# A change to a kernel

A Trainium2 kernel in raw Bass. Each change is traced through the code before it is run; then its result is given, and at the end why.

## The inputs

The reference program's inputs, by name, type and shape:

~~~text
x: float32 [8, 256, 512]
ctx_2048: float32 [8, 256, 512]
g_xattn: float32 [1]
g_ffn: float32 [1]
L0_xattn_Wq: float32 [256, 256]
L0_xattn_bq: float32 [256]
L0_xattn_Wk: float32 [256, 256]
L0_xattn_bk: float32 [256]
L0_xattn_Wv: float32 [256, 256]
L0_xattn_bv: float32 [256]
L0_xattn_Wo: float32 [256, 256]
L0_xattn_bo: float32 [256]
L0_ffn_gate_w: float32 [12, 512]
L0_ffn_w1: float32 [12, 320, 512]
L0_ffn_w2: float32 [12, 512, 320]
L0_ffn_w3: float32 [12, 320, 512]
~~~

## The kernel

This version passes the check below. Parts that the changes do not touch are left out, as marked.

~~~python
from contextlib import ExitStack
import concourse.bass as bass
from concourse import mybir
ALU = mybir.AluOpType
ACT = mybir.ActivationFunctionType
AX_X = mybir.AxisListType.X
F32 = mybir.dt.float32
F16 = mybir.dt.float16
I32 = mybir.dt.int32
U32 = mybir.dt.uint32
U16 = mybir.dt.uint16
P = 128
EPS = 1e-5
class At:
    def __init__(self, i, mul, add):
        self.i, self.mul, self.add = i, mul, add
    def value(self, k=1, c=0):
        if self.i is None:
            return k * self.add + c
        return self.i * (k * self.mul) + (k * self.add + c)
    def before(self, n):
        return At(self.i, self.mul, self.add - n)
def wait(eng, sem, at, k, c=0, alone=None):
    if at.i is None and k * at.add + c <= 0:
        return
    assert k * at.add + c > 0, "a wait against nothing in a loop's first round"
    value = at.value(k, c)
    if alone is not None and at.i is not None:
        value = eng.to_reg(value)
        eng.wait_ge(alone, 1)
    eng.wait_ge(sem, value)
class Signals:
    def __init__(self, sem):
# ... lines 34 to 39 left out
        self.c_free = sem("c_free")
# ... lines 41 to 45 left out
        self.pv = sem("pv")
        self.os = sem("os")
        self.zl = sem("zl")
        self.rz = sem("rz")
        self.zst = sem("zst")
        self.oz = sem("oz")
        self.on = sem("on")
        self.xb = sem("xb")
        self.outst = sem("outst")
        self.x2h, self.x2l = sem("x2h"), sem("x2l")
        self.xnst = sem("xnst")
        self.ok = sem("ok")
        self.raw = sem("raw")
        self.top = sem("top")
        self.turned = sem("turned")
# ... lines 61 to 63 left out
def flamingo_kernel(nc, x, ctx_in, g_xattn, g_ffn, WqT, bq, WkT, bk, WvT, bv, WoT, bo, gateT, wall, out):
    B, C, T = x.shape
    H, DK = 16, C // 16
    CT, TT = C // P, T // P
    NE = gateT.shape[1]
    WCOL = wall.shape[2]
    FT = 3
    F = (WCOL - FT * T) // (2 * TT)
    assert -(-F // P) == FT
    FL = F - (FT - 1) * P
    TOP = 2
    TOK = B * C
    NT = TOK // P
    TILES = (TOP * TOK + NE * (P - 1)) // P
    SCALE = DK ** -0.5
    ZW = H * T // P
    G = H // 2
    SHIFT = 64.0
    PARTS = 3
    GROUPS, GH = H // 4, 4
    RING = 4
    UM = H * TT // 2
    Z_LEAST, Z_MOST = 1e-20, 1e30
    LO = 2048.0
    TR = 4
    EB = 4
    W2 = TT * 2 * F
    WS, HS = 256.0, 16.0
    WQ = WCOL // 4
    q_dram = nc.dram_tensor("q_parts", [2, C, T], F16).ap()
    k_dram = nc.dram_tensor("k_parts", [2, C, T], F16).ap()
    z_dram = nc.dram_tensor("inverse_sums", [GH, GROUPS, T], F32).ap()
    shift_dram = nc.dram_tensor("shift_rows", [H, T], F16).ap()
    xn_dram = nc.dram_tensor("tokens_normed", [TOK, 2 * T], F16).ap()
    w_dram = nc.dram_tensor("weight_parts", [NE, P, 2, WCOL], F16).ap()
# ... lines 99 to 102 left out
    with top:
        def sb(name, shape, dt=F32, stack=top):
            return stack.enter_context(nc.sbuf_tensor(name, shape, dt))
        def sem(name):
            return top.enter_context(nc.semaphore(name))
# ... lines 108 to 114 left out
        logits = sb("logits", [P, NT * NE])
# ... lines 116 to 120 left out
        maxima = sb("maxima", [P, H * TT])
        shift_t = sb("shift_t", [H * TT, P], F16)
        neg_half = sb("neg_half", [P, CT])
        att = ExitStack()
        ctx_sb = [sb(f"ctx{i}", [P, CT, T], F32, att) for i in range(2)]
        xn = sb("xn", [P, CT, T], F32, att)
        qf = sb("qf", [P, CT, T], F32, att)
        kf = sb("kf", [P, CT, T], F32, att)
        qs = sb("qs", [P, 2, CT, T], F16, att)
        ks = sb("ks", [P, 2, CT, T], F16, att)
        Q = [sb(f"Q{i}", [P, G, T], F16, att) for i in range(2)]
        K = [sb(f"K{i}", [P, G, T], F16, att) for i in range(2)]
        V = [sb(f"V{i}", [P, TT, H, 2 * DK], F32, att) for i in range(2)]
        prob = sb("prob", [P, RING, 2 * T], F32, att)
        osum = [sb(f"osum{i}", [P, GROUPS, T], F32, att) for i in range(2)]
        oc = sb("oc", [P, CT, T], F32, att)
        zc = sb("zc", [P, CT, T], F32, att)
        zl = sb("zl", [P, ZW], F32, att)
        zr = sb("zr", [P, ZW], F32, att)
# ... lines 140 to 156 left out
        veps2 = sb("veps2", [P, CT], F32, att)
        rstd2 = sb("rstd2", [P, CT], F32, att)
        att.close()
        top8 = sb("top8", [P, NT, 8])
        idx8 = sb("idx8", [P, NT, 8], U32)
        idxf = sb("idxf", [P, TOP, NT])
        dl = sb("dl", [P, NT])
        el = sb("el", [P, NT])
        el1 = sb("el1", [P, NT])
        cw = sb("cw", [P, TOP, NT])
        cwg = sb("cwg", [P, TOP, NT])
        iota_i = sb("iota_i", [P, P], I32)
        iota_f = sb("iota_f", [P, P])
        tok_i = sb("tok_i", [P, TOP * NT], I32)
        tok_f = sb("tok_f", [P, TOP * NT])
        onehot = sb("onehot", [P, TOP, NT, NE])
        picks = sb("picks", [P, NT, NE])
        count_et = sb("count_et", [P, NE * NT])
        keep_et = sb("keep_et", [P, NE * NT])
        upto_et = sb("upto_et", [P, NE * NT])
        prev_et = sb("prev_et", [P, NE * NT])
        tot_f = sb("tot_f", [P, NE])
# ... lines 179 to 189 left out
        til_f = sb("til_f", [P, TOP * NT])
        row_f = sb("row_f", [P, TOP * NT])
        row_hot = sb("row_hot", [P, TOP * NT, P], F16)
        til_tok = sb("til_tok", [P, TOP * NT, 4, TILES], F16)
        w_hi = sb("w_hi", [P, TOP * NT], F16)
        w_rest = sb("w_rest", [P, TOP * NT])
        w_lo = sb("w_lo", [P, TOP * NT], F16)
        slot_tok = sb("slot_tok", [P, TILES], U32)
        slot_out = sb("slot_out", [P, TILES], U32)
        slot_w = sb("slot_w", [P, TILES])
        slot_pad = sb("slot_pad", [P, TILES])
        spare = sb("spare", [P, 2])
# ... lines 202 to 204 left out
        eb_i = sb("eb_i", [P, TILES], I32)
        eo_i = sb("eo_i", [P, TILES], I32)
        table = sb("table", [P, 2 * TILES + NE], U16)
        W = sb("W", [P, EB * 2 * WCOL], F16)
        xg = [sb(f"xg{i}", [P, 2 * T], F16) for i in range(TR)]
        xT = [sb(f"xT{i}", [P, 2 * TT, P], F16) for i in range(2)]
        act1 = [sb(f"act1_{i}", [P, F]) for i in range(2)]
# ... lines 212 to 215 left out
        S = [top.enter_context(nc.psum_tensor(f"S{i}", [P, 2 * T], F32)) for i in range(2)]
        O = [top.enter_context(nc.psum_tensor(f"O{i}", [P, T], F32)) for i in range(2)]
        MA = top.enter_context(nc.psum_tensor("MA", [P, T], F32))
        MC = top.enter_context(nc.psum_tensor("MC", [P, T], F32))
# ... lines 220 to 233 left out
        s_done = sem("s_done")
        def both_runs(eng, attention):
            attention(eng, fast, False)
            eng.wait_ge(s_bad, 1)
            with eng.If(eng.value_load(bad[0:1, 0:1], min_val=0, max_val=1) > 0):
                attention(eng, slow, True)
        NCONST = 4 + 3 + 1 + 2 + 1
        s_const = sem("s_const")
        s_pool_c = sem("s_pool_c")
        s_init = sem("s_init")
        s_bias = sem("s_bias")
        s_tanh = sem("s_tanh")
        s_bog = sem("s_bog")
        s_vone = sem("s_vone")
        A_USES = {n: k for k, n in enumerate(("k0", "k1", "q0", "q1", "v0", "v1"))}
        C_USES = {n: k for k, n in enumerate(("o0", "o1", "t0", "t1", "lg", "lt"))}
        NA, NCU = len(A_USES), len(C_USES)
        EXTRA = {2: "k0", 4: "k1", 5: "q0", 7: "q1", 8: "o0", 9: "v0", 10: "o1", 11: "v1", 12: "t0", 13: "t1",
                 14: "lg", 15: "lt"}
        ON_AT, XN2_AT = 7, 11
        VS = GROUPS * TT
        def quarters(t):
            if t.i is None and t.add == 0:
                steps, experts = (3, 6, 9, 12, 13, 14, 15, 15), (0, 1)
            elif t.i is None and t.add == B:
                steps, experts = (0, 2, 4, 6, 8, 10, 12, 14), (NE - 3, NE - 2)
            elif t.i is None and t.add == B + 1:
                steps, experts = (0, 0, 1, 1), (NE - 1,)
            else:
                steps, experts = (0, 3, 6, 9), (t.before(-1),)
            experts = [e if isinstance(e, At) else At(None, 0, e) for e in experts]
            return [(v, experts[n // 4], n % 4) for n, v in enumerate(steps)]
        def slots(eng, slot):
            slot(eng, At(None, 0, 0), 0, True, False, False)
            slot(eng, At(None, 0, 1), 1, True, True, False)
            with eng.Fori(0, (B - 2) // 2) as i:
                slot(eng, At(i, 2, 2), 0, True, True, True)
                slot(eng, At(i, 2, 3), 1, True, True, True)
            slot(eng, At(None, 0, B), 0, False, True, True)
            slot(eng, At(None, 0, B + 1), 1, False, False, True)
        s_r = sem("s_r")
        s_wexp = sem("s_wexp")
        s_rank = sem("s_rank")
        s_tab = sem("s_tab")
        s_tok = sem("s_tok")
        s_table = sem("s_table")
        s_w = [sem(f"s_w{i}") for i in range(EB)]
        s_wr = sem("s_wr")
        s_wf = [sem(f"s_wf{i}") for i in range(2)]
        s_whi, s_wlo = sem("s_whi"), sem("s_wlo")
        s_wst = [sem(f"s_wst{i}") for i in range(2)]
# ... lines 285 to 294 left out
        s_y = sem("s_y")
        s_yo = sem("s_yo")
        def tiles(eng, step):
            first = TR - 1
            rounds = (TILES - first - 1) // TR
            for n in range(first):
                step(eng, At(None, 0, n), n)
            with eng.Fori(0, rounds) as i:
                for n in range(first, first + TR):
                    step(eng, At(i, TR, n), n)
            for n in range(first + rounds * TR, TILES):
                step(eng, At(None, 0, n), n)
        s_add = sem("s_add")
        s_stored = sem("s_stored")
        s_spare = sem("s_spare")
        ranks, hots = [0], [0]
        block = top.enter_context(nc.Block())
        @block.sync
        def _(sp):
# ... lines 314 to 321 left out
            def attention(sp, g, guard):
                sp.sem_inc(g.oz, 16)
                sp.sem_inc(g.xnst, 16)
                def load_batch(b, par):
                    sp.dma_start(res[:, bass.ds(b.value(CT * T), CT * T)].rearrange("p (m t) -> p m t", m=CT),
                                 x_v[bass.ds(b.value(), 1)].rearrange("b p m t -> p (b m) t")).then_inc(g.xc, 16)
                    sp.dma_start(ctx_sb[par][:, :, :],
                                 c_v[bass.ds(b.value(), 1)].rearrange("b p m t -> p (b m) t")).then_inc(g.xc, 16)
                def slot(sp, t, par, a, b_, c):
# ... lines 331 to 345 left out
                    if c:
                        bc = t.before(2)
                        wait(sp, g.os, bc, GROUPS, GROUPS, s_bog)
                        wait(sp, g.on, bc, 1, 1)
                        for j in range(GH):
                            sp.dma_start(zl[32 * j:32 * (j + 1), :], osum[par][2 * DK * j + DK:2 * DK * j + DK + 1, :, :])\
                                .then_inc(g.zl, 16)
                        for half in range(2):
                            for j in range(GH):
                                dst0 = 64 * half + DK * j
                                src = osum[par][2 * DK * j:2 * DK * j + DK, half::2, :]
                                sp.dma_start(oc[dst0:dst0 + DK, :, :], src).then_inc(g.oz, 16)
                        wait(sp, g.rz, bc, 1, 1)
                        sp.dma_start(z_dram.rearrange("j g t -> (j g t)").rearrange("(p n) -> p n", p=P), zr[:, :])\
                            .then_inc(g.zst, 16)
                        wait(sp, g.zst, bc, 16, 16)
                        for half in range(2):
                            for j in range(GH):
# ... lines 364 to 394 left out
            sp.sem_inc(s_stored, 1)
            sp.wait_ge(s_pool_c, 5)
            for n in range(TT):
                sp.dma_start(out[TOK:TOK + P, n * P:(n + 1) * P], ones[:, :]).then_inc(s_spare, 16)
            sp.wait_ge(s_done, 2)
            for n in range(2):
                sp.wait_ge(s_wst[n], 16 * 2 * NE)
            for e in range(NE):
                if e == EB:
                    sp.wait_ge(s_table, 1)
                if e >= EB:
                    end = sp.value_load(table[0:1, 2 * TILES + e - EB:2 * TILES + e - EB + 1], min_val=1,
                                        max_val=TILES + 1)
                    sp.wait_ge(s_y, end)
                sp.dma_start(W[:, (e % EB) * 2 * WCOL:(e % EB + 1) * 2 * WCOL],
                             w_dram[e].rearrange("p h n -> p (h n)")).then_inc(s_wr, 16)
                sp.wait_ge(s_wr, 16 * (e + 1))
        @block.gpsimd
        def _(pool):
            pool.memset(ident[:, :], 0.0).then_inc(s_pool_c, 1)
            pool.memset(ones[:, :], 1.0).then_inc(s_pool_c, 1)
            pool.memset(neg_half[:, :], -0.5).then_inc(s_pool_c, 1)
            pool.wait_ge(s_pool_c, 3)
            pool.affine_select(out=ident[:, :], in_=ident[:, :], compare_op=ALU.not_equal, fill=1.0, base=0,
                               pattern=[[-1, P]], channel_multiplier=1).then_inc(s_pool_c, 1)
            pool.affine_select(out=below[:, :], in_=ones[:, :], compare_op=ALU.is_gt, fill=0.0, base=0,
                               pattern=[[1, P]], channel_multiplier=-1).then_inc(s_pool_c, 1)
            pool.wait_ge(s_pool_c, 5)
            pool.tensor_copy(ident16[:, :], ident[:, :]).then_inc(s_vone, 1)
            for i in range(2):
                pool.memset(V[i][:, :, :, DK:2 * DK], 1.0).then_inc(s_vone, 1)
            def attention(pool, g, guard):
                def slot(pool, t, par, a, b_, c):
                    if a:
                        pool.wait_ge(s_pool_c, 5)
                        wait(pool, g.mv, t, CT, CT, s_pool_c)
                        pool.tensor_scalar(veps[:, :], mv[:, :, 1], EPS, None, ALU.add).then_inc(g.veps, 1)
                        wait(pool, g.veps, t, 1, 1)
                        pool.tensor_tensor(rstd[:, :], veps[:, :], neg_half[:, :], ALU.pow).then_inc(g.rstd, 1)
                        for f, parts, hi, lo in ((kf, ks, g.kh, g.kl), (qf, qs, g.qh, g.ql)):
                            wait(pool, hi, t, 1, 1)
                            pool.tensor_tensor(parts[:, 1], f[:, :, :], parts[:, 0], ALU.subtract).then_inc(lo, 1)
                    if c:
                        bc = t.before(2)
                        wait(pool, g.mv2, bc, CT, CT, s_pool_c)
                        pool.tensor_scalar(veps2[:, :], mv2[:, :, 1], EPS, None, ALU.add).then_inc(g.veps2, 1)
                        wait(pool, g.veps2, bc, 1, 1)
                        pool.tensor_tensor(rstd2[:, :], veps2[:, :], neg_half[:, :], ALU.pow).then_inc(g.rstd2, 1)
                        wait(pool, g.x2h, bc, 1, 1)
                        pool.tensor_tensor(xs2[:, 1], xn2[:, :, :], xs2[:, 0], ALU.subtract).then_inc(g.x2l, 1)
                slots(pool, slot)
            both_runs(pool, attention)
            pool.wait_ge(s_done, 2)
            pool.iota(iota_i[:, :], pattern=[[1, P]], base=0, channel_multiplier=0).then_inc(s_pool_c, 1)
            pool.iota(tok_i[:, :], pattern=[[0, TOP], [P, NT]], base=0, channel_multiplier=1).then_inc(s_pool_c, 1)
            pool.memset(keep_et[:, :], 1.0).then_inc(s_pool_c, 1)
            pool.wait_ge(s_pool_c, 8)
            pool.tensor_copy(iota_f[:, :], iota_i[:, :]).then_inc(s_pool_c, 1)
            pool.tensor_copy(tok_f[:, :], tok_i[:, :]).then_inc(s_pool_c, 1)
            pool.memset(keep_et[:, ::NT], 0.0).then_inc(s_pool_c, 1)
            pool.wait_ge(s_tok, 3)
            def gather(j):
                if j >= TR:
                    pool.wait_ge(s_xt, j - TR + 1)
                pool.indirect_dma_start(out=xg[j % TR][:, :], out_offset=None, in_=xn_dram[:, :],
                                        in_offset=bass.IndirectOffsetOnAxis(ap=slot_tok[:, j:j + 1], axis=0))\
                    .then_inc(s_xg[j % TR], 16)
# ... lines 462 to 477 left out
        def _(act):
# ... lines 479 to 486 left out
            def attention(act, g, guard):
                def load_quarter(e, c):
                    act.dma_start(wf[c % 2][:, :], wall[bass.ds(e.value(), 1), :, c * WQ:(c + 1) * WQ]
                                  .rearrange("e p n -> p (e n)")).then_inc(s_wf[c % 2], 16)
                def store_quarter(e, c):
                    wait(act, s_wlo, e, 4, c + 1, s_bias)
                    act.dma_start(w_dram[bass.ds(e.value(), 1), :, :, c * WQ:(c + 1) * WQ]
                                  .rearrange("e p h n -> p (e h) n"), wp[c % 2][:, :, :]).then_inc(s_wst[c % 2], 16)
                    e, c = (e, c + 2) if c < 2 else (e.before(-1), c - 2)
                    if e.i is not None or e.add < NE:
                        load_quarter(e, c)
                if not guard:
                    for n in range(2):
                        load_quarter(At(None, 0, 0), n)
                def slot(act, t, par, a, b_, c):
                    splits = [] if guard else quarters(t)
                    if not b_:
                        for _, e, c in splits:
                            store_quarter(e, c)
                        return
                    b = t.before(1)
                    for u in range(2 * VS):
                        wait(act, g.full, b, 2 * VS, u + 1)
                        wait(act, g.pv, b, VS, u // 2 - RING // 2 + 1)
                        act.activation(prob[:, u % RING, :], S[u % 2][:, :], ACT.Exp, scale=SCALE).then_inc(g.exp, 1)
                        for v, e, c in splits:
                            if u == 2 * min(v + 2, VS - 1) + 1:
                                store_quarter(e, c)
                slots(act, slot)
            both_runs(act, attention)
            act.wait_ge(s_wexp, 1)
            act.activation(el[:, :], dl[:, :], ACT.Exp).then_inc(s_wexp, 1)
            def gate_tile(act, j, n):
                wait(act, s_h, j, 1, 1)
                if n >= 2:
                    wait(act, s_hh, j, 1, -1)
                act.activation(act1[n % 2][:, :], h1_ps, ACT.Silu, scale=1.0 / WS).then_inc(s_silu, 1)
            def hi_part(act, j, n):
                wait(act, s_hh, j, 1, 1)
                if n >= 2:
                    wait(act, s_ht, j, 1, -1)
                act.activation(hs[n % 2][:, 0:F], hh[n % 2][:, :], ACT.Copy).then_inc(s_hi, 1)
            def weigh(act, j, n):
                wait(act, s_y, j, 1, 2)
                if n >= TR:
                    wait(act, s_add, j, 16, 16 - 16 * TR)
                act.activation(yo[n % TR][:, :], y_ps[:, :], ACT.Copy, scale=slot_w[:, bass.ds(j.value(), 1)])\
                    .then_inc(s_yo, 1)
            def step(act, j, n):
                gate_tile(act, j, n)
                hi_part(act, j, n)
                if n >= 1:
                    weigh(act, j.before(1), n - 1)
# ... lines 540 to 543 left out
        def _(dve):
# ... lines 545 to 547 left out
            dve.wait_ge(s_tanh, 1)
            dve.tensor_scalar(bog_c, bo_c, tg_c[:, 0:1], None, ALU.mult).then_inc(s_bog, 1)
            dve.wait_ge(s_bog, 1)
            def attention(dve, g, guard):
                dve.sem_inc(g.c_free, 1)
                dve.sem_inc(g.on, 1)
                if not guard:
                    dve.memset(ok[:, :], 1.0).then_inc(g.ok, 1)
                def rest(b, m, n=1):
                    return res[:, bass.ds(b.value(CT * T, m * T), n * T)]
                def split_quarter(e, c):
                    wait(dve, s_wf[c % 2], e, 16 * 2, 16 * (c // 2 + 1), s_tanh)
                    wait(dve, s_wst[c % 2], e, 16 * 2, 16 * (c // 2), s_tanh)
                    dve.tensor_scalar(wp[c % 2][:, 0], wf[c % 2][:, :], WS, None, ALU.mult).then_inc(s_whi, 1)
                    wait(dve, s_whi, e, 4, c + 1)
                    dve.scalar_tensor_tensor(out=wp[c % 2][:, 1], in0=wf[c % 2][:, :], scalar=WS,
                                             in1=wp[c % 2][:, 0], op0=ALU.mult, op1=ALU.subtract).then_inc(s_wlo, 1)
                def slot(dve, t, par, a, b_, c):
                    bb, bc = t.before(1), t.before(2)
                    if b_ and guard:
# ... lines 568 to 573 left out
                        wait(dve, g.turned, bb, 1, 1)
                        wait(dve, g.shst, bb, 16)
                        dve.tensor_scalar(shift_t[:, :], O[0][0:H * TT, 0:P], -1.0 / SHIFT, None, ALU.mult)\
                            .then_inc(g.shift, 1)
                    if c:
                        for m in range(CT):
                            dve.tensor_scalar(rest(bc, m), rest(bc, m), bog_c[:, m:m + 1], None, ALU.add)\
                                .then_inc(g.xb, 1)
                    splits = [] if guard else quarters(t)
                    for v, e, n in splits:
                        if v == 0:
                            split_quarter(e, n)
                    if c:
                        wait(dve, g.zl, bc, 16 * GH, 16 * GH)
                        if not guard:
                            for n, (bound, op) in enumerate(((Z_LEAST, ALU.is_ge), (Z_MOST, ALU.is_le))):
                                wait(dve, g.ok, bc, 2, 1 + n)
# ... lines 591 to 600 left out
                    for v in range(VS):
# ... lines 602 to 605 left out
                        if a and v == 1:
                            wait(dve, g.rstd, t, 1, 1)
                            wait(dve, g.a_full, t, NA)
                            for m in range(CT):
                                dve.tensor_scalar(xn[:, m, :], rest(t, m), mv[:, m, 0:1], rstd[:, m:m + 1],
                                                  ALU.subtract, ALU.mult).then_inc(g.xn, 1)
                        if c and v == ON_AT:
                            wait(dve, g.oz, bc, 16 * 16, 16 * 16 + 16)
                            dve.tensor_tensor(on[:, :, :], oc[:, :, :], zc[:, :, :], ALU.mult).then_inc(g.on, 1)
                        if a and what in A_USES:
                            wait(dve, g.a_full, t, NA, A_USES[what] + 1)
# ... lines 617 to 665 left out
                        if b_ and v % TT == TT - 1:
                            g4 = v // TT
                            wait(dve, g.pv, bb, VS, v + 1)
                            wait(dve, g.oz, bb, 16 * 16, 16 - 16 * 16)
                            dve.tensor_copy(osum[1 - par][:, g4, :], O[g4 % 2][:, :]).then_inc(g.os, 1)
                slots(dve, slot)
                if not guard:
# ... lines 673 to 675 left out
                    dve.wait_ge(s_oksum, 1)
                    dve.tensor_scalar(bad[:, :], MC[:, 0:1], P - 0.5, None, ALU.is_lt).then_inc(s_bad, 1)
                dve.wait_ge(g.xnst, 16 * B + 16)
            both_runs(dve, attention)
            steps = [0]
            def done(ins):
                steps[0] += 1
                ins.then_inc(s_r, 1)
                return steps[0]
            def then(n):
                dve.wait_ge(s_r, n)
            dve.sem_inc(s_done, 1)
            dve.wait_ge(s_done, 2)
            for n in range(NT):
                last = done(dve.max(top8[:, n, :], logits[:, n * NE:(n + 1) * NE]))
            then(last)
            for n in range(NT):
                last = done(dve.max_index(idx8[:, n, :], top8[:, n, :], logits[:, n * NE:(n + 1) * NE]))
            dve.tensor_tensor(dl[:, :], top8[:, :, 1], top8[:, :, 0], ALU.subtract).then_inc(s_wexp, 1)
            then(last)
            last = done(dve.tensor_copy(idxf[:, :, :], idx8[:, :, 0:TOP].rearrange("p n k -> p k n")))
            then(last)
            dve.wait_ge(s_pool_c, 11)
            e_row = iota_f[:, 0:NE].unsqueeze(1).to_broadcast([P, NT, NE])
            for k in range(TOP):
                last = done(dve.tensor_tensor(onehot[:, k], e_row, idxf[:, k].unsqueeze(2).to_broadcast([P, NT, NE]),
# ... lines 702 to 762 left out
            PAIRS = TOP * NT
            last = done(dve.tensor_tensor(til_tok[:, :, 0, :], iota_f[:, 0:TILES].unsqueeze(1).to_broadcast([P, PAIRS, TILES]),
                                          til_f[:, :].unsqueeze(2).to_broadcast([P, PAIRS, TILES]), ALU.is_equal))
            then(last)
            for n, values in enumerate((tok_f, w_hi, w_lo)):
                last = done(dve.tensor_tensor(til_tok[:, :, 1 + n, :], til_tok[:, :, 0, :],
                                              values[:, :].unsqueeze(2).to_broadcast([P, PAIRS, TILES]), ALU.mult))
            last = done(dve.tensor_tensor(row_hot[:, :, :], iota_f[:, :].unsqueeze(1).to_broadcast([P, PAIRS, P]),
                                          row_f[:, :].unsqueeze(2).to_broadcast([P, PAIRS, P]), ALU.is_equal))
            hots[0] = last
            last = done(dve.tensor_tensor(le[:, :, :], endt[:, :].unsqueeze(1).to_broadcast([P, TILES, NE]),
                                          iota_f[:, 0:TILES].unsqueeze(2).to_broadcast([P, TILES, NE]), ALU.is_le))
            then(last)
# ... lines 776 to 785 left out
            last = done(dve.tensor_copy(et_f[:, :], eb_i[:, :]))
            then(last)
            dve.tensor_scalar(table[:, TILES:2 * TILES], et_f[:, :], float(2 * WCOL), None, ALU.mult).then_inc(s_table, 1)
            dve.wait_ge(s_tab, 1)
            tab = MC[:, 0:4 * TILES].rearrange("p (k n) -> p k n", k=4)
            dve.tensor_copy(slot_tok[:, :], tab[:, 1]).then_inc(s_tok, 1)
            last = done(dve.tensor_scalar(slot_pad[:, :], tab[:, 0], spare[:, 0:1], spare[:, 1:2], ALU.mult, ALU.add))
            last = done(dve.tensor_scalar(slot_w[:, :], tab[:, 3], 1.0 / (LO * WS * HS), None, ALU.mult))
            then(last)
            dve.tensor_tensor(slot_out[:, :], tab[:, 1], slot_pad[:, :], ALU.add).then_inc(s_tok, 1)
            dve.scalar_tensor_tensor(out=slot_w[:, :], in0=tab[:, 2], scalar=1.0 / (WS * HS), in1=slot_w[:, :],
                                     op0=ALU.mult, op1=ALU.add).then_inc(s_tok, 1)
            def x_out(dve, j, n):
                wait(dve, s_xt, j, 1, 1)
                if n >= 2:
                    wait(dve, s_h, j, 1, -1)
                dve.tensor_copy(xT[n % 2][:, :, :], xt_ps.rearrange("p (k n) -> p k n", n=P)).then_inc(s_xT, 1)
# ... lines 803 to 824 left out
        def _(pe):
# ... lines 826 to 917 left out
                def slot(pe, t, par, a, b_, c):
                    bb, bc = t.before(1), t.before(2)
                    first = t.i is None and t.add == 1
                    last_b = t.i is None and t.add == B
                    if b_ and guard:
                        row_maxima(bb, 1 - par)
                    if b_ and (first or guard):
                        scores(bb, 1 - par, 0)
                    for v in range(VS):
                        if b_ and v + 1 < VS:
                            scores(bb, 1 - par, v + 1)
                        what = EXTRA.get(v)
                        if a and what in A_USES:
                            project(t, par, what)
                        if c and what in C_USES:
                            output(bc, what)
                        if b_:
                            if v == VS - 1 and not last_b and not guard:
                                scores(t, par, 0)
                            values(bb, 1 - par, v)
# ... lines 938 to 946 left out
            pe.matmul(MA[:, 0:NT * NE], below[:, :], picks[:, :, :].rearrange("p n e -> p (n e)"), start=True, stop=True)
            pe.matmul(MC[:, 0:NT * NE], ones[:, :], picks[:, :, :].rearrange("p n e -> p (n e)"), start=True, stop=True)\
                .then_inc(s_rank, 1)
            pe.wait_ge(s_r, hots[0])
            for n in range(TOP * NT):
                last = pe.matmul(MC[:, 0:4 * TILES], row_hot[:, n, :],
                                 til_tok[:, n, :, :].rearrange("p k n -> p (k n)"), start=(n == 0),
                                 stop=(n == TOP * NT - 1))
            last.then_inc(s_tab, 1)
            pe.wait_ge(s_table, 1)
            pe.sem_inc(s_y, 1)
            def turn_x(j, n):
                pe.wait_ge(s_xg[n % TR], At(j.i, j.mul // TR, j.add // TR).value(16, 16))
                wait(pe, s_xT, j, 1)
                for k in range(2 * TT):
                    last = pe.transpose(xt_ps[:, k * P:(k + 1) * P], xg[n % TR][:, k * P:(k + 1) * P], ident16[:, :])
                last.then_inc(s_xt, 1)
            def weights_of(j):
                landed = pe.value_load(table[0:1, bass.ds(j.value(), 1)], min_val=16, max_val=16 * NE)
                return landed, ((landed - 16) & (16 * (EB - 1))) * (2 * WCOL // 16)
            def hidden(j, par, off):
                for k in range(TT):
                    for xp, wp_ in ((0, 0), (0, 1), (1, 0)):
                        for n, ps in enumerate((h1_ps, h3_ps)):
                            last = pe.matmul(ps, xT[par][:, xp * TT + k, :],
                                             W[:, bass.ds(off + (wp_ * WCOL + (2 * k + n) * F), F)],
                                             start=(k == 0 and (xp, wp_) == (0, 0)),
                                             stop=(k == TT - 1 and (xp, wp_) == (1, 0)))
                last.then_inc(s_h, 1)
            def turn_h(j, par):
                wait(pe, s_lo, j, 1, 1)
                wait(pe, s_hT, j, 2)
                for k in range(FT):
                    n = P if k < FT - 1 else FL
                    for part in range(2):
                        c = part * F + k * P
                        last = pe.transpose(ht_ps[0:n, (2 * k + part) * P:(2 * k + part + 1) * P], hs[par][:, c:c + n],
                                            ident16[:, :])
                last.then_inc(s_ht, 1)
            def down(j, par, off):
                wait(pe, s_hT, j, 2, 2)
                wait(pe, s_yo, j, 1)
                for k in range(FT):
                    n = P if k < FT - 1 else FL
                    for hp, wp_ in ((0, 0), (0, 1), (1, 0)):
                        last = pe.matmul(y_ps[:, :], hT[par][0:n, 2 * k + hp, :],
                                         W[0:n, bass.ds(off + (wp_ * WCOL + W2 + k * T), T)],
                                         start=(k == 0 and (hp, wp_) == (0, 0)),
                                         stop=(k == FT - 1 and (hp, wp_) == (1, 0)))
                last.then_inc(s_y, 1)
# ... lines 997 to 1013 left out
def kernel(**inputs):
# ... lines 1015 to 1019 left out
    NE, F, T = w1.shape
    FT = -(-F // P)
# ... lines 1022 to 1037 left out
    args = [nc.dram_tensor(k, v.shape, mybir.dt.from_np(v.dtype), kind="ExternalInput").ap()
            for k, v in arrays.items()]
    B, C, T = a["x"].shape
    out = nc.dram_tensor("out", [B * C + P, T], F32, kind="ExternalOutput").ap()
# ... lines 1042 to 1045 left out
~~~

## The check

Each version is built for the chip and then run in the instruction-level simulator with its race detector on. The run must end, and the outputs must be finite and agree with the reference within bounds. A version can fail by a data race, a semaphore race, a deadlock, NaN or inf, wrong values, a read of memory that it has not written, or a refusal by the build. The simulator fills memory that was never written with NaN and refuses most reads of bytes that still belong to an earlier tile. The race detector takes semaphore waits and drains, with what follows from them, as order. Queue order serves between TensorE's matmuls and transposes, except in the row-tile case below; on another engine it does not order a compute instruction's write after an earlier compute instruction's read, whatever the distance. It also counts as data races, when nothing orders them, two engines on one PSUM bank and 32-partition quadrant, reads included; two matmuls from different row tiles of one tiling mode into one bank and quadrant; and two Pool instructions in which different Q7 cores both read or both write the same 16 partitions, the cores being counted from each operand's start partition. A wait on an engine's compute instruction covers its earlier compute instructions. Most reads of SBUF or PSUM bytes last written under another tensor's name are refused, padding included.

## Change 1, to the kernel above

~~~diff
--- before.py
+++ after.py
@@ -84,6 +84,7 @@
     RING = 4
     UM = H * TT // 2
     Z_LEAST, Z_MOST = 1e-20, 1e30
+    HOT = TOP * NT // 4
     LO = 2048.0
     TR = 4
     EB = 4
@@ -121,17 +122,24 @@
         maxima = sb("maxima", [P, H * TT])
         shift_t = sb("shift_t", [H * TT, P], F16)
         neg_half = sb("neg_half", [P, CT])
+        top8 = sb("top8", [P, NT, 8])
+        idx8 = sb("idx8", [P, NT, 8], U32)
+        iota_i = sb("iota_i", [P, P], I32)
+        iota_f = sb("iota_f", [P, P])
+        tok_i = sb("tok_i", [P, TOP * NT], I32)
+        tok_f = sb("tok_f", [P, TOP * NT])
+        keep_et = sb("keep_et", [P, NE * NT])
         att = ExitStack()
+        Q = [sb(f"Q{i}", [P, G, T], F16, att) for i in range(2)]
+        K = [sb(f"K{i}", [P, G, T], F16, att) for i in range(2)]
+        V = [sb(f"V{i}", [P, TT, H, 2 * DK], F32, att) for i in range(2)]
+        prob = sb("prob", [P, RING, 2 * T], F32, att)
         ctx_sb = [sb(f"ctx{i}", [P, CT, T], F32, att) for i in range(2)]
         xn = sb("xn", [P, CT, T], F32, att)
         qf = sb("qf", [P, CT, T], F32, att)
         kf = sb("kf", [P, CT, T], F32, att)
         qs = sb("qs", [P, 2, CT, T], F16, att)
         ks = sb("ks", [P, 2, CT, T], F16, att)
-        Q = [sb(f"Q{i}", [P, G, T], F16, att) for i in range(2)]
-        K = [sb(f"K{i}", [P, G, T], F16, att) for i in range(2)]
-        V = [sb(f"V{i}", [P, TT, H, 2 * DK], F32, att) for i in range(2)]
-        prob = sb("prob", [P, RING, 2 * T], F32, att)
         osum = [sb(f"osum{i}", [P, GROUPS, T], F32, att) for i in range(2)]
         oc = sb("oc", [P, CT, T], F32, att)
         zc = sb("zc", [P, CT, T], F32, att)
@@ -157,22 +165,16 @@
         veps2 = sb("veps2", [P, CT], F32, att)
         rstd2 = sb("rstd2", [P, CT], F32, att)
         att.close()
-        top8 = sb("top8", [P, NT, 8])
-        idx8 = sb("idx8", [P, NT, 8], U32)
+        W = sb("W", [P, EB * 2 * WCOL], F16)
         idxf = sb("idxf", [P, TOP, NT])
         dl = sb("dl", [P, NT])
         el = sb("el", [P, NT])
         el1 = sb("el1", [P, NT])
         cw = sb("cw", [P, TOP, NT])
         cwg = sb("cwg", [P, TOP, NT])
-        iota_i = sb("iota_i", [P, P], I32)
-        iota_f = sb("iota_f", [P, P])
-        tok_i = sb("tok_i", [P, TOP * NT], I32)
-        tok_f = sb("tok_f", [P, TOP * NT])
         onehot = sb("onehot", [P, TOP, NT, NE])
         picks = sb("picks", [P, NT, NE])
         count_et = sb("count_et", [P, NE * NT])
-        keep_et = sb("keep_et", [P, NE * NT])
         upto_et = sb("upto_et", [P, NE * NT])
         prev_et = sb("prev_et", [P, NE * NT])
         tot_f = sb("tot_f", [P, NE])
@@ -190,7 +192,8 @@
         til_f = sb("til_f", [P, TOP * NT])
         row_f = sb("row_f", [P, TOP * NT])
         row_hot = sb("row_hot", [P, TOP * NT, P], F16)
-        til_tok = sb("til_tok", [P, TOP * NT, 4, TILES], F16)
+        til_tok = sb("til_tok", [P, TOP * NT, 2, TILES], F16)
+        til_w = sb("til_w", [P, TOP * NT, 2, TILES], F16)
         w_hi = sb("w_hi", [P, TOP * NT], F16)
         w_rest = sb("w_rest", [P, TOP * NT])
         w_lo = sb("w_lo", [P, TOP * NT], F16)
@@ -205,7 +208,6 @@
         eb_i = sb("eb_i", [P, TILES], I32)
         eo_i = sb("eo_i", [P, TILES], I32)
         table = sb("table", [P, 2 * TILES + NE], U16)
-        W = sb("W", [P, EB * 2 * WCOL], F16)
         xg = [sb(f"xg{i}", [P, 2 * T], F16) for i in range(TR)]
         xT = [sb(f"xT{i}", [P, 2 * TT, P], F16) for i in range(2)]
         act1 = [sb(f"act1_{i}", [P, F]) for i in range(2)]
@@ -240,6 +242,8 @@
         NCONST = 4 + 3 + 1 + 2 + 1
         s_const = sem("s_const")
         s_pool_c = sem("s_pool_c")
+        s_num = sem("s_num")
+        s_tilw = sem("s_tilw")
         s_init = sem("s_init")
         s_bias = sem("s_bias")
         s_tanh = sem("s_tanh")
@@ -251,10 +255,11 @@
         EXTRA = {2: "k0", 4: "k1", 5: "q0", 7: "q1", 8: "o0", 9: "v0", 10: "o1", 11: "v1", 12: "t0", 13: "t1",
                  14: "lg", 15: "lt"}
         ON_AT, XN2_AT = 7, 11
+        OZ = 16 * 4 * GH
         VS = GROUPS * TT
         def quarters(t):
             if t.i is None and t.add == 0:
-                steps, experts = (3, 6, 9, 12, 13, 14, 15, 15), (0, 1)
+                steps, experts = (12, 12, 13, 13, 14, 14, 15, 15), (0, 1)
             elif t.i is None and t.add == B:
                 steps, experts = (0, 2, 4, 6, 8, 10, 12, 14), (NE - 3, NE - 2)
             elif t.i is None and t.add == B + 1:
@@ -307,7 +312,7 @@
         s_add = sem("s_add")
         s_stored = sem("s_stored")
         s_spare = sem("s_spare")
-        ranks, hots = [0], [0]
+        ranks, hots, wparts = [0], [], [0]
         block = top.enter_context(nc.Block())
         @block.sync
         def _(sp):
@@ -347,17 +352,16 @@
                         bc = t.before(2)
                         wait(sp, g.os, bc, GROUPS, GROUPS, s_bog)
                         wait(sp, g.on, bc, 1, 1)
-                        for j in range(GH):
-                            sp.dma_start(zl[32 * j:32 * (j + 1), :], osum[par][2 * DK * j + DK:2 * DK * j + DK + 1, :, :])\
-                                .then_inc(g.zl, 16)
+                        sp.dma_start(zl[:, :], osum[par][DK::2 * DK, :, :]).then_inc(g.zl, 16)
                         for half in range(2):
                             for j in range(GH):
+                                if (half, j) == (1, 0):
+                                    wait(sp, g.rz, bc, 1, 1)
+                                    sp.dma_start(z_dram.rearrange("j g t -> (j g t)").rearrange("(p n) -> p n", p=P),
+                                                 zr[:, :]).then_inc(g.zst, 16)
                                 dst0 = 64 * half + DK * j
                                 src = osum[par][2 * DK * j:2 * DK * j + DK, half::2, :]
                                 sp.dma_start(oc[dst0:dst0 + DK, :, :], src).then_inc(g.oz, 16)
-                        wait(sp, g.rz, bc, 1, 1)
-                        sp.dma_start(z_dram.rearrange("j g t -> (j g t)").rearrange("(p n) -> p n", p=P), zr[:, :])\
-                            .then_inc(g.zst, 16)
                         wait(sp, g.zst, bc, 16, 16)
                         for half in range(2):
                             for j in range(GH):
@@ -396,19 +400,15 @@
             sp.wait_ge(s_pool_c, 5)
             for n in range(TT):
                 sp.dma_start(out[TOK:TOK + P, n * P:(n + 1) * P], ones[:, :]).then_inc(s_spare, 16)
-            sp.wait_ge(s_done, 2)
-            for n in range(2):
-                sp.wait_ge(s_wst[n], 16 * 2 * NE)
-            for e in range(NE):
-                if e == EB:
-                    sp.wait_ge(s_table, 1)
-                if e >= EB:
-                    end = sp.value_load(table[0:1, 2 * TILES + e - EB:2 * TILES + e - EB + 1], min_val=1,
-                                        max_val=TILES + 1)
-                    sp.wait_ge(s_y, end)
+            sp.wait_ge(s_table, 1)
+            for e in range(EB, NE):
+                end = sp.value_load(table[0:1, 2 * TILES + e - EB:2 * TILES + e - EB + 1], min_val=1,
+                                    max_val=TILES + 1)
+                sp.wait_ge(s_y, end)
+                sp.wait_ge(s_wr, 16 * e)
                 sp.dma_start(W[:, (e % EB) * 2 * WCOL:(e % EB + 1) * 2 * WCOL],
                              w_dram[e].rearrange("p h n -> p (h n)")).then_inc(s_wr, 16)
-                sp.wait_ge(s_wr, 16 * (e + 1))
+            sp.wait_ge(s_wr, 16 * NE)
         @block.gpsimd
         def _(pool):
             pool.memset(ident[:, :], 0.0).then_inc(s_pool_c, 1)
@@ -423,6 +423,13 @@
             pool.tensor_copy(ident16[:, :], ident[:, :]).then_inc(s_vone, 1)
             for i in range(2):
                 pool.memset(V[i][:, :, :, DK:2 * DK], 1.0).then_inc(s_vone, 1)
+            pool.iota(iota_i[:, :], pattern=[[1, P]], base=0, channel_multiplier=0).then_inc(s_num, 1)
+            pool.iota(tok_i[:, :], pattern=[[0, TOP], [P, NT]], base=0, channel_multiplier=1).then_inc(s_num, 1)
+            pool.memset(keep_et[:, :], 1.0).then_inc(s_num, 1)
+            pool.wait_ge(s_num, 3)
+            pool.tensor_copy(iota_f[:, :], iota_i[:, :]).then_inc(s_num, 1)
+            pool.tensor_copy(tok_f[:, :], tok_i[:, :]).then_inc(s_num, 1)
+            pool.memset(keep_et[:, ::NT], 0.0).then_inc(s_num, 1)
             def attention(pool, g, guard):
                 def slot(pool, t, par, a, b_, c):
                     if a:
@@ -444,14 +451,11 @@
                         pool.tensor_tensor(xs2[:, 1], xn2[:, :, :], xs2[:, 0], ALU.subtract).then_inc(g.x2l, 1)
                 slots(pool, slot)
             both_runs(pool, attention)
-            pool.wait_ge(s_done, 2)
-            pool.iota(iota_i[:, :], pattern=[[1, P]], base=0, channel_multiplier=0).then_inc(s_pool_c, 1)
-            pool.iota(tok_i[:, :], pattern=[[0, TOP], [P, NT]], base=0, channel_multiplier=1).then_inc(s_pool_c, 1)
-            pool.memset(keep_et[:, :], 1.0).then_inc(s_pool_c, 1)
-            pool.wait_ge(s_pool_c, 8)
-            pool.tensor_copy(iota_f[:, :], iota_i[:, :]).then_inc(s_pool_c, 1)
-            pool.tensor_copy(tok_f[:, :], tok_i[:, :]).then_inc(s_pool_c, 1)
-            pool.memset(keep_et[:, ::NT], 0.0).then_inc(s_pool_c, 1)
+            pool.wait_ge(s_r, wparts[0])
+            for n, values in enumerate((w_hi, w_lo)):
+                pool.tensor_tensor(til_w[:, :, n, :], til_tok[:, :, 0, :],
+                                   values[:, :].unsqueeze(2).to_broadcast([P, TOP * NT, TILES]), ALU.mult)\
+                    .then_inc(s_tilw, 1)
             pool.wait_ge(s_tok, 3)
             def gather(j):
                 if j >= TR:
@@ -513,7 +517,16 @@
                             if u == 2 * min(v + 2, VS - 1) + 1:
                                 store_quarter(e, c)
                 slots(act, slot)
+                act.wait_ge(g.pv, B * VS)
+                act.wait_ge(g.oz, OZ * B + 16)
             both_runs(act, attention)
+            for n in range(2):
+                act.wait_ge(s_wst[n], 16 * 2 * NE)
+            for e in range(EB):
+                if e >= 1:
+                    act.wait_ge(s_wr, 16 * e)
+                act.dma_start(W[:, e * 2 * WCOL:(e + 1) * 2 * WCOL], w_dram[e].rearrange("p h n -> p (h n)"))\
+                    .then_inc(s_wr, 16)
             act.wait_ge(s_wexp, 1)
             act.activation(el[:, :], dl[:, :], ACT.Exp).then_inc(s_wexp, 1)
             def gate_tile(act, j, n):
@@ -548,6 +561,20 @@
             dve.wait_ge(s_tanh, 1)
             dve.tensor_scalar(bog_c, bo_c, tg_c[:, 0:1], None, ALU.mult).then_inc(s_bog, 1)
             dve.wait_ge(s_bog, 1)
+            steps = [0]
+            def done(ins):
+                steps[0] += 1
+                ins.then_inc(s_r, 1)
+                return steps[0]
+            def then(n):
+                dve.wait_ge(s_r, n)
+            def best(n0, n1):
+                for n in range(n0, n1):
+                    last = done(dve.max(top8[:, n, :], logits[:, n * NE:(n + 1) * NE]))
+                then(last)
+                for n in range(n0, n1):
+                    last = done(dve.max_index(idx8[:, n, :], top8[:, n, :], logits[:, n * NE:(n + 1) * NE]))
+                return last
             def attention(dve, g, guard):
                 dve.sem_inc(g.c_free, 1)
                 dve.sem_inc(g.on, 1)
@@ -575,6 +602,8 @@
                         wait(dve, g.shst, bb, 16)
                         dve.tensor_scalar(shift_t[:, :], O[0][0:H * TT, 0:P], -1.0 / SHIFT, None, ALU.mult)\
                             .then_inc(g.shift, 1)
+                    if not (a or b_):
+                        best(0, NT - CT)
                     if c:
                         for m in range(CT):
                             dve.tensor_scalar(rest(bc, m), rest(bc, m), bog_c[:, m:m + 1], None, ALU.add)\
@@ -584,7 +613,7 @@
                         if v == 0:
                             split_quarter(e, n)
                     if c:
-                        wait(dve, g.zl, bc, 16 * GH, 16 * GH)
+                        wait(dve, g.zl, bc, 16, 16)
                         if not guard:
                             for n, (bound, op) in enumerate(((Z_LEAST, ALU.is_ge), (Z_MOST, ALU.is_le))):
                                 wait(dve, g.ok, bc, 2, 1 + n)
@@ -610,7 +639,7 @@
                                 dve.tensor_scalar(xn[:, m, :], rest(t, m), mv[:, m, 0:1], rstd[:, m:m + 1],
                                                   ALU.subtract, ALU.mult).then_inc(g.xn, 1)
                         if c and v == ON_AT:
-                            wait(dve, g.oz, bc, 16 * 16, 16 * 16 + 16)
+                            wait(dve, g.oz, bc, OZ, OZ + 16)
                             dve.tensor_tensor(on[:, :, :], oc[:, :, :], zc[:, :, :], ALU.mult).then_inc(g.on, 1)
                         if a and what in A_USES:
                             wait(dve, g.a_full, t, NA, A_USES[what] + 1)
@@ -666,7 +695,7 @@
                         if b_ and v % TT == TT - 1:
                             g4 = v // TT
                             wait(dve, g.pv, bb, VS, v + 1)
-                            wait(dve, g.oz, bb, 16 * 16, 16 - 16 * 16)
+                            wait(dve, g.oz, bb, OZ, 16 - OZ)
                             dve.tensor_copy(osum[1 - par][:, g4, :], O[g4 % 2][:, :]).then_inc(g.os, 1)
                 slots(dve, slot)
                 if not guard:
@@ -677,25 +706,14 @@
                     dve.tensor_scalar(bad[:, :], MC[:, 0:1], P - 0.5, None, ALU.is_lt).then_inc(s_bad, 1)
                 dve.wait_ge(g.xnst, 16 * B + 16)
             both_runs(dve, attention)
-            steps = [0]
-            def done(ins):
-                steps[0] += 1
-                ins.then_inc(s_r, 1)
-                return steps[0]
-            def then(n):
-                dve.wait_ge(s_r, n)
             dve.sem_inc(s_done, 1)
             dve.wait_ge(s_done, 2)
-            for n in range(NT):
-                last = done(dve.max(top8[:, n, :], logits[:, n * NE:(n + 1) * NE]))
-            then(last)
-            for n in range(NT):
-                last = done(dve.max_index(idx8[:, n, :], top8[:, n, :], logits[:, n * NE:(n + 1) * NE]))
+            last = best(NT - CT, NT)
             dve.tensor_tensor(dl[:, :], top8[:, :, 1], top8[:, :, 0], ALU.subtract).then_inc(s_wexp, 1)
             then(last)
             last = done(dve.tensor_copy(idxf[:, :, :], idx8[:, :, 0:TOP].rearrange("p n k -> p k n")))
             then(last)
-            dve.wait_ge(s_pool_c, 11)
+            dve.wait_ge(s_num, 6)
             e_row = iota_f[:, 0:NE].unsqueeze(1).to_broadcast([P, NT, NE])
             for k in range(TOP):
                 last = done(dve.tensor_tensor(onehot[:, k], e_row, idxf[:, k].unsqueeze(2).to_broadcast([P, NT, NE]),
@@ -764,12 +782,19 @@
             last = done(dve.tensor_tensor(til_tok[:, :, 0, :], iota_f[:, 0:TILES].unsqueeze(1).to_broadcast([P, PAIRS, TILES]),
                                           til_f[:, :].unsqueeze(2).to_broadcast([P, PAIRS, TILES]), ALU.is_equal))
             then(last)
-            for n, values in enumerate((tok_f, w_hi, w_lo)):
-                last = done(dve.tensor_tensor(til_tok[:, :, 1 + n, :], til_tok[:, :, 0, :],
-                                              values[:, :].unsqueeze(2).to_broadcast([P, PAIRS, TILES]), ALU.mult))
-            last = done(dve.tensor_tensor(row_hot[:, :, :], iota_f[:, :].unsqueeze(1).to_broadcast([P, PAIRS, P]),
-                                          row_f[:, :].unsqueeze(2).to_broadcast([P, PAIRS, P]), ALU.is_equal))
-            hots[0] = last
+            wparts[0] = last
+            last = done(dve.tensor_tensor(til_tok[:, :, 1, :], til_tok[:, :, 0, :],
+                                          tok_f[:, :].unsqueeze(2).to_broadcast([P, PAIRS, TILES]), ALU.mult))
+            for n in range(0, PAIRS, HOT):
+                hots.append(done(dve.tensor_tensor(
+                    row_hot[:, n:n + HOT, :], iota_f[:, :].unsqueeze(1).to_broadcast([P, HOT, P]),
+                    row_f[:, n:n + HOT].unsqueeze(2).to_broadcast([P, HOT, P]), ALU.is_equal)))
+            dve.wait_ge(s_tab, 1)
+            tab = MC[:, 0:2 * TILES].rearrange("p (k n) -> p k n", k=2)
+            dve.tensor_copy(slot_tok[:, :], tab[:, 1]).then_inc(s_tok, 1)
+            last = done(dve.tensor_scalar(slot_pad[:, :], tab[:, 0], spare[:, 0:1], spare[:, 1:2], ALU.mult, ALU.add))
+            then(last)
+            dve.tensor_tensor(slot_out[:, :], tab[:, 1], slot_pad[:, :], ALU.add).then_inc(s_tok, 1)
             last = done(dve.tensor_tensor(le[:, :, :], endt[:, :].unsqueeze(1).to_broadcast([P, TILES, NE]),
                                           iota_f[:, 0:TILES].unsqueeze(2).to_broadcast([P, TILES, NE]), ALU.is_le))
             then(last)
@@ -786,14 +811,10 @@
             last = done(dve.tensor_copy(et_f[:, :], eb_i[:, :]))
             then(last)
             dve.tensor_scalar(table[:, TILES:2 * TILES], et_f[:, :], float(2 * WCOL), None, ALU.mult).then_inc(s_table, 1)
-            dve.wait_ge(s_tab, 1)
-            tab = MC[:, 0:4 * TILES].rearrange("p (k n) -> p k n", k=4)
-            dve.tensor_copy(slot_tok[:, :], tab[:, 1]).then_inc(s_tok, 1)
-            last = done(dve.tensor_scalar(slot_pad[:, :], tab[:, 0], spare[:, 0:1], spare[:, 1:2], ALU.mult, ALU.add))
-            last = done(dve.tensor_scalar(slot_w[:, :], tab[:, 3], 1.0 / (LO * WS * HS), None, ALU.mult))
-            then(last)
-            dve.tensor_tensor(slot_out[:, :], tab[:, 1], slot_pad[:, :], ALU.add).then_inc(s_tok, 1)
-            dve.scalar_tensor_tensor(out=slot_w[:, :], in0=tab[:, 2], scalar=1.0 / (WS * HS), in1=slot_w[:, :],
+            dve.wait_ge(s_tab, 2)
+            last = done(dve.tensor_scalar(slot_w[:, :], MA[:, TILES:2 * TILES], 1.0 / (LO * WS * HS), None, ALU.mult))
+            then(last)
+            dve.scalar_tensor_tensor(out=slot_w[:, :], in0=MA[:, 0:TILES], scalar=1.0 / (WS * HS), in1=slot_w[:, :],
                                      op0=ALU.mult, op1=ALU.add).then_inc(s_tok, 1)
             def x_out(dve, j, n):
                 wait(dve, s_xt, j, 1, 1)
@@ -947,11 +968,16 @@
             pe.matmul(MA[:, 0:NT * NE], below[:, :], picks[:, :, :].rearrange("p n e -> p (n e)"), start=True, stop=True)
             pe.matmul(MC[:, 0:NT * NE], ones[:, :], picks[:, :, :].rearrange("p n e -> p (n e)"), start=True, stop=True)\
                 .then_inc(s_rank, 1)
-            pe.wait_ge(s_r, hots[0])
             for n in range(TOP * NT):
-                last = pe.matmul(MC[:, 0:4 * TILES], row_hot[:, n, :],
-                                 til_tok[:, n, :, :].rearrange("p k n -> p (k n)"), start=(n == 0),
-                                 stop=(n == TOP * NT - 1))
+                if n % HOT == 0:
+                    pe.wait_ge(s_r, hots[n // HOT])
+                last = pe.matmul(MC[:, 0:2 * TILES], row_hot[:, n, :], til_tok[:, n, :, :].rearrange("p k n -> p (k n)"),
+                                 start=(n == 0), stop=(n == TOP * NT - 1))
+            last.then_inc(s_tab, 1)
+            pe.wait_ge(s_tilw, 2)
+            for n in range(TOP * NT):
+                last = pe.matmul(MA[:, 0:2 * TILES], row_hot[:, n, :], til_w[:, n, :, :].rearrange("p k n -> p (k n)"),
+                                 start=(n == 0), stop=(n == TOP * NT - 1))
             last.then_inc(s_tab, 1)
             pe.wait_ge(s_table, 1)
             pe.sem_inc(s_y, 1)
~~~

### Trace

1. Diff inventory.
 - HOT = TOP*NT//4 is new.
 - top8, idx8, iota_i, iota_f, tok_i, tok_f and keep_et move ahead of `att`. Q, K, V and prob move to its start.
 - W moves to just after `att.close()`.
 - til_tok shrinks to 2 planes and til_w is new.
 - Semaphores s_num and s_tilw are new. OZ names 16*4*GH. The split schedule of slot 0 is later.
 - `ranks, hots, wparts = [0], [], [0]`.
 - SP: one zl DMA, the z_dram store moves up, and SP keeps only weight loads EB..NE-1.
 - Pool: iota and keep_et work moves to the start; a til_w product is added behind `pool.wait_ge(s_r, wparts[0])`.
 - ACT: waits on g.pv and g.oz, then the loads of W 0..EB-1.
 - DVE: steps/done/then/best move above attention; best(0, NT-CT) is called in the last slot. The hot matrix comes in four pieces, and slot_tok and slot_out come earlier.
 - PE: two accumulation groups, MC[0:2*TILES] and MA[0:2*TILES].

2. Sizes. `2 * DK * j` over four j must span 128 partitions, so DK=16, C=256, CT=2, GROUPS=4. The quarter steps run to 15, so VS=16, TT=4, T=512. OZ = 16*4*4 = 256 = 16*16, so all oz thresholds keep their values.

3. W against the attention buffers. Q, K, V and prob take 16 KiB each, 64 KiB together, and ctx_sb takes 8 KiB more. W is 16*WCOL bytes with WCOL = 1536+8F and F at most 384, so at most 73728 bytes, exactly 72 KiB. It covers at most Q, K, V, prob and ctx_sb. ACT waits `g.pv` for B*VS, the last value matmul, which covers earlier PE reads. In a taken slow run the same waits use that run's semaphores. The remaining users of ctx_sb are in partly omitted lines. Nothing printed conflicts.

4. zl DMA. The source `osum[par][DK::2 * DK, :, :]` is 4 partitions (16, 48, 80, 112) by 4 by 512, which is 8192 elements. The target is 128 by 64, also 8192, in the same order as four pieces of 32 partitions. The partition step sits in dim 0. One DMA gives 16, and the wait is `16, 16`. Counts agree.

5. z_dram store. `g.rz` comes from DVE after the zl wait. DVE's zl wait needs only the one zl DMA, which SP issues before its rz wait. No cycle is printed here.

6. Weight loads. ACT issues e=0..3 with s_wr waits 16, 32, 48. SP then waits 16*e from e=4, so each threshold needs all earlier loads. Only one load is in flight at a time and the counts are clean.

7. Pool constants. s_num reaches 3 after the two iotas and the memset, then 6. DVE waits `s_num` for 6. The buffers now lie outside `att`, so no attention tensor touches their bytes. s_pool_c stays at 5, and no printed wait asks for more.

8. The new Pool product: what number does its wait hold? `pool.wait_ge(s_r, wparts[0])` is executed as Python when the gpsimd body is built. `wparts[0] = last` is assigned in the DVE body, which stands after the gpsimd and ACT bodies. `hots` and `ranks` are read only in the PE body, which stands after DVE's, so they see filled values; the new `hots[n // HOT]` on a list that starts empty relies on that order. In the Pool body, `wparts` still holds its initial 0. The emitted wait is s_r >= 0, which holds at once.

9. What Pool then reads. After `both_runs(pool, attention)` Pool has waited only for s_bad, and the old `pool.wait_ge(s_done, 2)` is gone. It runs `tensor_tensor(til_w[:, :, n, :], til_tok[:, :, 0, :], values...)` with til_tok and w_hi, then w_lo. The only printed writer of til_tok[:, :, 0] is DVE's is_equal. That comes after `best(NT - CT, NT)`, one-hot, the `s_rank` exchange with PE and the rank arithmetic, all of it later than s_bad on the DVE queue. All three inputs lie past W, in space reused from `att`. Their bytes therefore either hold attention tensors under other names or were never written, so the read is refused. DVE increments s_bad and still has `dve.wait_ge(g.xnst, ...)`, the s_done exchange and the whole routing chain ahead. Pool has nothing to hold it, so the read comes first.

10. Could that be reported as a race first? The conflicting DVE write has not happened when Pool reads. The earlier attention writers of bytes beyond W (such as xn, qf, kf, qs, ks) are largely behind s_bad. The invalid read itself is met before any later write.

11. s_r counting in best. `both_runs` builds attention twice, the second time inside `eng.If`. The call under `if not (a or b_)` has no guard test, so `steps[0]` grows by 2*(NT-CT) in each build. With the slow branch not taken, s_r is really 2*(NT-CT) while the Python count is 4*(NT-CT). The first `then(last)` of best(NT-CT, NT) asks for 4*(NT-CT)+CT and at most 2*(NT-CT)+CT can arrive. NT = B*CT with B above 1, so DVE would hang there. This is a second fault, and it shows only when everything has stopped, while Pool's read of step 9 does not depend on DVE reaching that point.

12. best's read of logits for batch B-2 right after slot B needs an order on DVE's own write. The Trainium skill says a same-engine read after write needs a semaphore. The logits copy and its waits are in omitted lines, so this stays open.

13. PE groups. MC is restarted with start=True at n=0 after hots[0], which follows the rank reads on DVE. MA is likewise rewritten after that. Two separate banks mean one group's clearing does not touch the other's bits. DVE reads MC after s_tab 1 and MA after s_tab 2. PE writes MA while DVE reads MC, in different banks. Clean.

14. Operand legality of the Pool product: all tensors are in SBUF, none in PSUM, each core on its own partitions. The build has no printed reason to refuse it.

15. Weighing. Two faults stand on the printed lines. The Pool wait of value 0 lets Pool read til_tok and w_hi before any write under those names, soon after attention ends. The s_r miscount hangs DVE when the slow branch is skipped, but is noticed only once all engines stop. The forecast is an invalid read first, with a hang next and a data race report as the other possible label.

Verdict before the run: it reads memory that it has not written, or goes out of bounds (chance of passing: 3 in 100).

### Result

The version failed with a data race.

~~~text
RaceCondition: Single-core race (core 0)
READ(logits) without proper synchronization with prior op WRITE(logits) which is DVE instruction #384, but this READ is only synchronized with DVE instructions through #383.
Prior Instruction I-3663 : DVE TensorCopy wait:S[f_c_full]>=42 out=[dt.float32@logits_set+144:[[192, 128], [1, 24]]] in=[dt.float32@MC_set:[[512, 128], [1, 24]]]  update:S[f_c_free]++1
Current Instruction I-3679 : DVE Max out=[dt.float32@top8_set+96:[[128, 128], [1, 8]]] in=[dt.float32@logits_set+144:[[192, 128], [1, 12]]]  update:S[s_r]++1
~~~

## Trying a fix

Step 12 left this order open. The prior TensorCopy waits f_c_full>=42, which is 6 uses for each of 7 batches, and writes 24 logits of batch B-2 at offset 144. The current Max is from best(0, NT - CT); DVE is synchronized only through #383, and #384 is the copy. The added call after slot B set it off. A repair needs a completion wait at or after the copy. The osum copy at v 15 likely follows it, as C uses lie in left-out lines above; `g.os` at GROUPS * B is the total SP already waits for. Steps 8, 9 and 11 also hold: Pool's wait is 0, and s_r is counted for two builds. These need a semaphore of their own for Pool and a counter per run.

~~~diff
--- before.py
+++ after.py
@@ -59,4 +59,5 @@
         self.top = sem("top")
         self.turned = sem("turned")
+        self.best = sem("best")
         self.shift = sem("shift")
         self.shst = sem("shst")
@@ -244,4 +245,5 @@
         s_pool_c = sem("s_pool_c")
         s_num = sem("s_num")
+        s_til = sem("s_til")
         s_tilw = sem("s_tilw")
         s_init = sem("s_init")
@@ -313,5 +315,5 @@
         s_stored = sem("s_stored")
         s_spare = sem("s_spare")
-        ranks, hots, wparts = [0], [], [0]
+        ranks, hots = [0], []
         block = top.enter_context(nc.Block())
         @block.sync
@@ -452,5 +454,5 @@
                 slots(pool, slot)
             both_runs(pool, attention)
-            pool.wait_ge(s_r, wparts[0])
+            pool.wait_ge(s_til, 1)
             for n, values in enumerate((w_hi, w_lo)):
                 pool.tensor_tensor(til_w[:, :, n, :], til_tok[:, :, 0, :],
@@ -569,11 +571,11 @@
             def then(n):
                 dve.wait_ge(s_r, n)
-            def best(n0, n1):
+            def best(n0, n1, mark):
                 for n in range(n0, n1):
-                    last = done(dve.max(top8[:, n, :], logits[:, n * NE:(n + 1) * NE]))
-                then(last)
+                    dve.max(top8[:, n, :], logits[:, n * NE:(n + 1) * NE]).then_inc(mark, 1)
+                dve.wait_ge(mark, n1 - n0)
                 for n in range(n0, n1):
-                    last = done(dve.max_index(idx8[:, n, :], top8[:, n, :], logits[:, n * NE:(n + 1) * NE]))
-                return last
+                    dve.max_index(idx8[:, n, :], top8[:, n, :], logits[:, n * NE:(n + 1) * NE]).then_inc(mark, 1)
+                return 2 * (n1 - n0)
             def attention(dve, g, guard):
                 dve.sem_inc(g.c_free, 1)
@@ -604,5 +606,6 @@
                             .then_inc(g.shift, 1)
                     if not (a or b_):
-                        best(0, NT - CT)
+                        wait(dve, g.os, bc, GROUPS, GROUPS)
+                        best(0, NT - CT, g.best)
                     if c:
                         for m in range(CT):
@@ -709,5 +712,5 @@
             dve.sem_inc(s_done, 1)
             dve.wait_ge(s_done, 2)
-            last = best(NT - CT, NT)
+            last = steps[0] = best(NT - CT, NT, s_r)
             dve.tensor_tensor(dl[:, :], top8[:, :, 1], top8[:, :, 0], ALU.subtract).then_inc(s_wexp, 1)
             then(last)
@@ -780,8 +783,7 @@
             then(last)
             PAIRS = TOP * NT
-            last = done(dve.tensor_tensor(til_tok[:, :, 0, :], iota_f[:, 0:TILES].unsqueeze(1).to_broadcast([P, PAIRS, TILES]),
-                                          til_f[:, :].unsqueeze(2).to_broadcast([P, PAIRS, TILES]), ALU.is_equal))
-            then(last)
-            wparts[0] = last
+            dve.tensor_tensor(til_tok[:, :, 0, :], iota_f[:, 0:TILES].unsqueeze(1).to_broadcast([P, PAIRS, TILES]),
+                              til_f[:, :].unsqueeze(2).to_broadcast([P, PAIRS, TILES]), ALU.is_equal).then_inc(s_til, 1)
+            dve.wait_ge(s_til, 1)
             last = done(dve.tensor_tensor(til_tok[:, :, 1, :], til_tok[:, :, 0, :],
                                           tok_f[:, :].unsqueeze(2).to_broadcast([P, PAIRS, TILES]), ALU.mult))
~~~

The g.os wait covers the last osum copy and every earlier DVE instruction, so it closes the logits race if that copy follows #384. The two runs count best apart, so s_r starts at the final best. Pool reads til_tok, w_hi and w_lo only after s_til. Three semaphores are added. The main remaining risk is a fault of the large change in left-out lines: W over attention buffers, or spare's writer now standing after its reader. Chance of passing: 72 in 100.

The patched version passed the check.

The run confirms that the `g.os` wait closes the reported race and that the rest passes with it; the patched version was not run on a chip. The try guessed that left-out lines put the copy ahead of the last osum copy. DVE now waits for that osum copy too, a possible overlap given up, while the early `best` stays. No run tested the `s_til` and counter hunks alone, and none is shown to take the slow branch.

## Why change 1 failed

The rule comes from the message and the check's terms: DVE queue order does not order a read after DVE's own write; a wait on that instruction's completion, or on a later compute instruction's, does, and so does a drain. Before the change no Max ran until `dve.wait_ge(g.xnst, 16 * B + 16)` and `dve.wait_ge(s_done, 2)` had passed, which likely ordered it.

On a chip this pair is likely harmless. The Trainium skill (VectorE) measured stale same-engine reads but says one intervening DVE op removes them; here the Max operations for n=0 to 11 stand between. It still asks for a semaphore.

The trace in hindsight. Step 12 named this very pair, then left it open, and step 15 dropped it from the ranking. `EXTRA` places `"lt"` at v=15, the last step of slot B, and `best` stands ahead of the printed waits of the `c` part of slot B+1. The `g.pv` wait at v=15 is for PE's value matmuls and is not shown to follow the copy.

Step 15 forecast Pool's invalid read as the first failure. But Pool waits for `s_bad`, which DVE raises only after `slots(dve, slot)`, so the Max comes earlier.

Both other faults stand in the printed lines, though no run showed them. With NT=16 and CT=2 the s_r count is 58 asked against 30 reachable with the slow branch skipped. The patched version has neither.

To carry over. When reads are hoisted into an earlier slot of the same engine, find the last write of any bytes they cover and the wait or drain that observes its completion. An order left open in a trace must still be ranked by when it is met.
